# A change to a kernel

A Trainium2 kernel in raw Bass. Each change is traced through the code before it is run; then its result is given, and at the end why.

## The inputs

From the reference program:

~~~python
kernel_name = 'mk_lm_tower_d1_tok_ids512_r4_daef56'
~~~

The reference program's inputs, by name, type and shape:

~~~text
x: int32 [16, 256]
fside_BS_position: float32 [16, 256]
L0_tok_embeddings: float32 [3072, 128]
L0_tok_centers: float32 [3072]
L0_tok_log_variances: float32 [3072]
L0_attn_W_DQ: float32 [128, 64]
L0_attn_W_UQ: float32 [64, 256]
L0_attn_W_QR: float32 [64, 256]
L0_attn_W_DKV: float32 [128, 128]
L0_attn_W_UK: float32 [128, 64]
L0_attn_W_UV: float32 [128, 128]
L0_attn_W_KR: float32 [128, 64]
L0_attn_W_VR: float32 [128, 512]
L0_attn_W_O: float32 [512, 128]
L0_attn_q_ln_w: float32 [64]
L0_attn_kv_ln_w: float32 [128]
L0_attn_q_head_norm_w: float32 [64]
L0_attn_k_head_norm_w: float32 [64]
L0_ffn_w1: float32 [64, 128, 256]
L0_ffn_b1: float32 [64, 256]
L0_ffn_w2: float32 [64, 256, 128]
L0_ffn_b2: float32 [64, 128]
L0_ffn_router_w: float32 [128, 64]
L0_ffn_router_b: float32 [64]
~~~

## The kernel

This version passes the check below. Parts that the changes do not touch are left out, as marked.

~~~python
from contextlib import ExitStack
import numpy as np
import concourse.bass as bass
from concourse import mybir
F32 = mybir.dt.float32
F32R = mybir.dt.float32r
I32 = mybir.dt.int32
ACT = mybir.ActivationFunctionType
ALU = mybir.AluOpType
AX = mybir.AxisListType
P = 128
BATCH, SEQ, DIM = 16, 256, 128
TOKENS = BATCH * SEQ
TILES = TOKENS // P
# ... lines 15 to 18 left out
HEADS, KV, HD, DN, DR = 8, 2, 64, 32, 32
GROUP = HEADS // KV
LQ, LKV = 64, 128
# ... lines 22 to 35 left out
C_Q, C_KV, C_KR, C_COLS = 0, LQ, LQ + LKV, LQ + LKV + KV * DR + DIM
C_RES = C_COLS - DIM
NH = HEADS + KV
def after(eng, sem, value):
    if not isinstance(value, int) or value > 0:
        eng.wait_ge(sem, value)
def hold(eng, sem, value):
    eng.wait_ge(sem, value)
    if not isinstance(value, int):
        eng.nop(nofuse=True)
def chained(eng, sem, done):
    count = [done]
    def link(instruction):
        instruction.then_inc(sem, 1)
        count[0] = count[0] + 1
        hold(eng, sem, count[0])
    return link
def in_pairs(eng, step, n, body=2):
    for t in range(body):
        step(t, t)
    with eng.Fori(1, n // body) as i:
        for b in range(body):
            step(i * body + b, b)
def in_range(t, n):
    return not isinstance(t, int) or 0 <= t < n
# ... lines 61 to 67 left out
        ident = keep("ident", [P, P])
        ones_row = keep("ones_row", [1, P])
        pair_ident = keep("pair_ident", [P, EXPERTS])
        mv = keep("mv", [P, TILES, 2])
# ... lines 72 to 103 left out
                qk = mid.enter_context(nc.sbuf_tensor("qk", [P, TILES, NH, HD], F32))
                v_all = mid.enter_context(nc.sbuf_tensor("v_all", [P, TILES, KV * HD], F32))
                ss = mid.enter_context(nc.sbuf_tensor("ss", [P, TILES, 2], F32))
                hs = mid.enter_context(nc.sbuf_tensor("hs", [P, TILES, NH], F32))
                with ExitStack() as first:
                    c_raw = first.enter_context(nc.sbuf_tensor("c_raw", [P, TILES, C_COLS], F32))
# ... lines 110 to 119 left out
def load_attention(sp, w, loaded, w_dq, w_uq, w_qr, w_dkv, w_uk, w_uv, w_kr, w_vr, w_o, q_ln, kv_ln, q_hn, k_hn,
# ... lines 121 to 125 left out
    half = DR // 2
# ... lines 127 to 144 left out
    for c in range(2):
        at = slice(c * half, (c + 1) * half)
# ... lines 147 to 150 left out
    def sb(name, shape):
        return ctx.enter_context(nc.sbuf_tensor(name, shape, F32))
# ... lines 153 to 161 left out
def setup(nc, tok, pos, centers, logvar, emb, e, ident, pair_ident, ones_row, causal, npos):
    with ExitStack() as ctx:
        def sb(name, shape, dt=F32):
            return ctx.enter_context(nc.sbuf_tensor(name, shape, dt))
        def sem(name):
            return ctx.enter_context(nc.semaphore(name))
# ... lines 168 to 178 left out
        block = ctx.enter_context(nc.Block(name="setup"))
        @block.sync
        def _(sp):
            sp.dma_start(tok_rows[:], tok.rearrange("b (t p) -> (b t) p", p=P)).then_inc(rows_in, 16)
            sp.dma_start(pos_rows[:], pos.rearrange("b (t p) -> (b t) p", p=P)).then_inc(rows_in, 16)
            for to, row in ((e["cent"], centers), (e["neg_prec"], logvar)):
                sp.dma_start(to[:], row.rearrange("(a n) -> a n", a=1).broadcast_to([P, CENTERS])
                             ).then_inc(e["loads"], 16)
            sp.dma_start(e["table"][:], emb.rearrange("(c p) d -> p c d", p=P)).then_inc(e["loads"], 16)
        @block.gpsimd
        def _(pool):
            pool.memset(ident[:], 0.0).then_inc(zeroed, 1)
            pool.memset(causal[:], 0.0).then_inc(zeroed, 1)
            pool.memset(ones_row[:], 1.0).then_inc(zeroed, 1)
            pool.memset(pair_ident[:], 0.0).then_inc(zeroed, 1)
            pool.wait_ge(zeroed, 4)
            pool.affine_select(out=ident[:], in_=ident[:], compare_op=ALU.not_equal, fill=1.0, base=0,
                               pattern=[[-1, P]], channel_multiplier=1).then_inc(masks, 1)
            pool.affine_select(out=pair_ident[:], in_=pair_ident[:], compare_op=ALU.not_equal, fill=1.0, base=0,
                               pattern=[[-1, EXPERTS]], channel_multiplier=1).then_inc(masks, 1)
            pool.wait_ge(masks, 2)
            pool.affine_select(out=pair_ident[:], in_=pair_ident[:], compare_op=ALU.not_equal, fill=1.0,
                               base=-EXPERTS, pattern=[[-1, EXPERTS]], channel_multiplier=1).then_inc(masks, 1)
            pool.affine_select(out=causal[:], in_=causal[:], compare_op=ALU.is_ge, fill=MASKED, base=0,
                               pattern=[[-1, P]], channel_multiplier=1).then_inc(masks, 1)
        @block.vector
        def _(dve):
            dve.wait_ge(rows_in, 32)
            dve.tensor_copy(tok_f[:], tok_rows[:]).then_inc(posf, 1)
            dve.wait_ge(posf, 1)
            dve.scalar_tensor_tensor(out=abs_rows[:], in0=tok_f[:], scalar=CHR_JUMP, in1=pos_rows[:],
                                     op0=ALU.mult, op1=ALU.add).then_inc(abs_ready, 1)
            dve.wait_ge(pos_t, 1)
            dve.tensor_scalar(npos[:], ps_pos[:, 0:TILES], -1.0, None, ALU.mult)
        @block.tensor
        def _(pe):
            pe.wait_ge(masks, 4)
            pe.wait_ge(abs_ready, 1)
            pe.transpose(ps_pos[:, 0:TILES], abs_rows[:], ident[0:TILES, 0:TILES]).then_inc(pos_t, 1)
def embed(nc, e, h, ident, npos, mv, flag, general, load_weights):
# ... lines 219 to 222 left out
    with ExitStack() as ctx:
        def sb(name, shape, dt=F32):
            return ctx.enter_context(nc.sbuf_tensor(kind + name, shape, dt))
        def sem(name):
            return ctx.enter_context(nc.semaphore(kind + name))
# ... lines 228 to 237 left out
        stats = sb("stats", [P, 6])
        mvt = sb("mvt", [P, 2])
# ... lines 240 to 249 left out
        turned = sem("turned")
# ... lines 251 to 255 left out
        block = ctx.enter_context(nc.Block(name=kind + "embed"))
# ... lines 257 to 262 left out
        if load_weights is not None:
            @block.sync
            def _(sp):
                load_weights(sp)
        @block.scalar
        def _(act):
# ... lines 269 to 276 left out
            def copy_out(t):
                if in_range(t, TILES):
                    for k in range(PARTS):
                        act.wait_ge(turned, t * PARTS + (k + 1))
                        after(act, product, t)
                        act.activation(gauss_t[:, k], ps_t[k][:], ACT.Copy).then_inc(copied, 1)
            def step(t, r):
                square(t, r)
                exponential(t - 1, (r - 1) % RING)
                copy_out(t - 3)
            def body(act):
                if not general:
                    act.wait_ge(e["loads"], 48)
                    act.activation(neg_prec[:], neg_prec[:], ACT.Exp, scale=-1.0).then_inc(prec_exp, 1)
# ... lines 291 to 295 left out
        def _(pool):
            def step(t, r):
                pool.wait_ge(squared, t + 1)
                pool.tensor_tensor(z[:, r, :], z[:, r, :], neg_prec[:], ALU.mult).then_inc(z_ready, 1)
            def body(pool):
                if not general:
                    pool.wait_ge(prec, 1)
                in_pairs(pool, step, TILES, RING)
            engine_program(pool, body)
        @block.vector
        def _(dve):
            def quick_select(t, r):
                link = chained(dve, sel_step, t * 6)
# ... lines 309 to 322 left out
                dve.scalar_tensor_tensor(out=gauss[:, r, :], in0=z[:, r, :], scalar=top_b[:, TOPK - 9:TOPK - 8],
                                         in1=gauss[:, r, :], op0=ALU.is_ge, op1=ALU.mult,
                                         accum_out=wsum[:, r:r + 1]).then_inc(chosen, 1)
            def general_select(t, r):
                link = chained(dve, sel_step, t * 5)
# ... lines 328 to 337 left out
            def finish(t, r):
                if not in_range(t, TILES):
                    return
                link = chained(dve, fin_step, t * 4)
# ... lines 342 to 347 left out
                dve.tensor_copy(mv[:, t, :], mvt[:]).then_inc(tile_done, 1)
                hold(dve, tile_done, t + 1)
            def step(t, r):
                (general_select if general else quick_select)(t, r)
                finish(t - 2, (r - 2) % RING)
            def body(dve):
                if not general:
                    dve.memset(ones_col[:], 1.0).then_inc(flag_step, 1)
                    dve.wait_ge(prec_exp, 1)
                    dve.tensor_scalar(neg_prec[:], neg_prec[:], -0.5, None, ALU.mult).then_inc(prec, 1)
# ... lines 358 to 360 left out
                if not general:
                    dve.tensor_reduce(doubts[:], doubt[:], AX.X, ALU.max).then_inc(flag_step, 1)
# ... lines 363 to 366 left out
        def _(pe):
            def step(t, r):
                b = r % 2
                pe.wait_ge(chosen, t + 1)
                for k in range(PARTS):
                    after(pe, copied, (t - 1) * PARTS + (k + 1))
                    for c in range(PC):
                        at = (k * PC + c) * P
                        last = pe.transpose(ps_t[k][:, c, :], gauss[:, r, at:at + P], ident[:])
                    last.then_inc(turned, 1)
                after(pe, tile_done, t - 1)
                for k in range(PARTS):
                    pe.wait_ge(copied, t * PARTS + (k + 1))
                    for c in range(PC):
                        last = pe.matmul(ps_h[:, b, 0:DIM], gauss_t[:, k, c, :], table[:, k * PC + c, :],
                                         start=(k == 0 and c == 0), stop=(k == PARTS - 1 and c == PC - 1))
                last.then_inc(product, 1)
# ... lines 384 to 391 left out
def project(nc, h, ident, w, w_loaded, mv, rstd, c_raw, ss):
    with ExitStack() as ctx:
        def sb(name, shape, dt=F32):
            return ctx.enter_context(nc.sbuf_tensor(name, shape, dt))
        def sem(name):
            return ctx.enter_context(nc.semaphore(name))
        vr_t = sb("vr_t", [P, GROUP, DIM])
        ps_vr = ctx.enter_context(nc.psum_tensor("ps_vr", [P, GROUP, P], F32))
        ps_m = ctx.enter_context(nc.psum_tensor("ps_m", [P, 512], F32))
# ... lines 401 to 410 left out
        ps_c = ctx.enter_context(nc.psum_tensor("ps_c", [P, 2, 512], F32))
# ... lines 412 to 414 left out
        normed = sem("normed")
        turned = sem("p_turned")
# ... lines 417 to 420 left out
        block = ctx.enter_context(nc.Block(name="project"))
        @block.scalar
        def _(act):
            act.wait_ge(var_eps, 1)
            act.activation(root[:], shifted[:], ACT.Sqrt).then_inc(rooted, 1)
            def latents(t, b):
                act.wait_ge(projected, t + 1)
                act.activation(c_raw[:, t, :], ps_c[:, b, 0:C_COLS], ACT.Copy).then_inc(c_copied, 1)
                act.wait_ge(c_copied, t + 1)
                after(act, squared, t)
                act.activation(junk[:, C_Q:C_KV], c_raw[:, t, C_Q:C_KV], ACT.Square, accum_out=ss[:, t, 0:1])
                act.activation(junk[:, C_KV:C_KR], c_raw[:, t, C_KV:C_KR], ACT.Square, accum_out=ss[:, t, 1:2]
                               ).then_inc(squared, 1)
            def step(t, b):
                act.wait_ge(turned, t + 1)
                act.activation(x_t[:, b, :], ps_x[:, b, 0:P], ACT.Copy).then_inc(x_copied, 1)
                if not isinstance(t, int) or t >= 1:
                    latents(t - 1, 1 - b)
            in_pairs(act, step, TILES)
            latents(TILES - 1, 1)
        @block.vector
        def _(dve):
            dve.tensor_scalar(shifted[:], mv[:, :, 1], LN_EPS, None, ALU.add).then_inc(var_eps, 1)
            dve.wait_ge(w_loaded, 16 * LOADS_OF_ATTENTION)
            dve.tensor_scalar(w["q"][:], w["q_in"][:], w["qln"][:, 0:1], None, ALU.mult)
            dve.tensor_scalar(w["kv"][:], w["kv_in"][:], w["kvln"][:, 0:1], None, ALU.mult)
            dve.scalar_tensor_tensor(out=w["k_scale"][:], in0=w["hn"][:, 0:1], scalar=float(HD) ** -0.5,
                                     in1=w["hn"][:, 1:2], op0=ALU.mult, op1=ALU.mult)
# ... lines 449 to 453 left out
            dve.reciprocal(rstd[:], root[:]).then_inc(rstd_ready, 1)
            dve.wait_ge(rstd_ready, 1)
            def add_residual(t):
                dve.wait_ge(c_copied, t + 1)
                dve.tensor_tensor(h[:, t, :], h[:, t, :], c_raw[:, t, C_RES:C_COLS], ALU.add)
            def step(t, b):
                after(dve, turned, t - 1)
                dve.tensor_scalar(xn[:, b, :], h[:, t, :], mv[:, t, 0:1], rstd[:, bass.ds(t, 1)], ALU.subtract,
                                  ALU.mult).then_inc(normed, 1)
                if not isinstance(t, int) or t >= 2:
                    add_residual(t - 2)
            in_pairs(dve, step, TILES)
            add_residual(TILES - 2)
            add_residual(TILES - 1)
        @block.tensor
        def _(pe):
            pe.wait_ge(w_loaded, 16 * LOADS_OF_ATTENTION)
            for j in range(GROUP):
                last = pe.transpose(ps_vr[:, j, :], w["vr_in"][:, j].rearrange("k g d -> k (g d)"), ident[:])
            last.then_inc(vr_turned, 1)
            pe.wait_ge(vr_copied, 1)
            for j in range(GROUP):
                last = pe.matmul(ps_m[:, 0:DIM], vr_t[:, j, :], w["out"][:, j, :], start=(j == 0),
                                 stop=(j == GROUP - 1))
            last.then_inc(m_ready, 1)
            pe.wait_ge(w_ready, 1)
            def product(t, b):
                pe.wait_ge(x_copied, t + 1)
                after(pe, c_copied, t - 1)
                pe.matmul(ps_c[:, b, 0:C_COLS], x_t[:, b, :], w["latent"][:], start=True, stop=True
                          ).then_inc(projected, 1)
            def step(t, b):
                pe.wait_ge(normed, t + 1)
                after(pe, x_copied, t - 1)
                pe.transpose(ps_x[:, b, 0:P], xn[:, b, :], ident[:]).then_inc(turned, 1)
                if not isinstance(t, int) or t >= 1:
                    product(t - 1, 1 - b)
            in_pairs(pe, step, TILES)
            product(TILES - 1, 1)
def heads(nc, ident, w_q, w_kv, cos2, sin2, c_raw, ss, qk, v_all, hs):
    with ExitStack() as ctx:
        def sb(name, shape, dt=F32):
            return ctx.enter_context(nc.sbuf_tensor(name, shape, dt))
        def sem(name):
            return ctx.enter_context(nc.semaphore(name))
        mean_sq = sb("mean_sq", [P, 2, TILES])
        root = sb("h_root", [P, 2, TILES])
        rms = sb("rms", [P, 2, TILES])
        cn = sb("cn", [P, 2, LQ + LKV])
# ... lines 503 to 509 stand in the diff
        mean_ready = sem("mean_ready")
        rooted = sem("h_rooted")
        rms_ready = sem("rms_ready")
        normed = sem("c_normed")
        turned = sem("c_turned")
        c_copied = sem("ct_copied")
# ... lines 516 to 521 stand in the diff
        def _(act):
            act.wait_ge(mean_ready, 2)
            act.activation(root[:], mean_sq[:], ACT.Sqrt).then_inc(rooted, 1)
            def copy_out(t, b):
                act.wait_ge(projected, t + 1)
                act.activation(qk[:, t, 0:HEADS, :], ps_q[:, b, :].rearrange("p (n d) -> p n d", d=HD), ACT.Copy)
                act.activation(qk[:, t, HEADS:NH, 0:DN], ps_kv[:, b, 0:KV * DN].rearrange("p (n d) -> p n d", d=DN),
                               ACT.Copy)
                act.activation(v_all[:, t, :], ps_kv[:, b, KV * DN:KV * (DN + HD)], ACT.Copy)
                act.activation(qk[:, t, HEADS:NH, DN:HD], c_raw[:, t, C_KR:C_RES].rearrange("p (n d) -> p n d", d=DR),
                               ACT.Copy).then_inc(out_copied, 1)
            def step(t, b):
                act.wait_ge(turned, t + 1)
                act.activation(c_t[0:LQ, b, 0:P], ps_ct[0:LQ, b, 0:P], ACT.Copy)
                act.activation(c_t[:, b, P:2 * P], ps_ct[:, b, P:2 * P], ACT.Copy).then_inc(c_copied, 1)
                if not isinstance(t, int) or t >= 1:
                    copy_out(t - 1, 1 - b)
            in_pairs(act, step, TILES)
            copy_out(TILES - 1, 1)
        @block.vector
        def _(dve):
            for k, n in enumerate((LQ, LKV)):
                dve.tensor_scalar(mean_sq[:, k, :], ss[:, :, k], 1.0 / n, RMS_EPS, ALU.mult, ALU.add
                                  ).then_inc(mean_ready, 1)
# ... lines 546 to 574 stand in the diff
                pe.wait_ge(c_copied, t + 1)
                after(pe, out_copied, t - 1)
                pe.matmul(ps_q[:, b, :], c_t[0:LQ, b, 0:P], w_q[:].rearrange("k j g d -> k (j g d)"), start=True,
                          stop=True)
                pe.matmul(ps_kv[:, b, 0:KV * (DN + HD)], c_t[:, b, P:2 * P], w_kv[:], start=True, stop=True
                          ).then_inc(projected, 1)
            def step(t, b):
                pe.wait_ge(normed, t + 1)
                if not isinstance(t, int) or t >= 2:
                    hold(pe, c_copied, t - 1)
                pe.transpose(ps_ct[0:LQ, b, 0:P], cn[:, b, 0:LQ], ident[:])
                pe.transpose(ps_ct[:, b, P:2 * P], cn[:, b, LQ:], ident[:]).then_inc(turned, 1)
                if not isinstance(t, int) or t >= 1:
                    product(t - 1, 1 - b)
            in_pairs(pe, step, TILES)
            product(TILES - 1, 1)
def attend(nc, h, ident, causal, w_out, k_scale, qk, v_all, hs, mv):
    UNITS = 2 * BATCH
    with ExitStack() as ctx:
        def sb(name, shape, dt=F32):
            return ctx.enter_context(nc.sbuf_tensor(name, shape, dt))
        def sem(name):
            return ctx.enter_context(nc.semaphore(name))
        mean_sq = sb("a_mean_sq", [P, TILES, NH])
# ... lines 599 to 611 stand in the diff
        ps_s = ctx.enter_context(nc.psum_tensor("ps_s", [P, HEADS, SEQ], F32))
        ps_p = ctx.enter_context(nc.psum_tensor("ps_p", [P, HEADS, P], F32))
        ps_qy = ctx.enter_context(nc.psum_tensor("ps_qy", [P, GROUP, P], F32))
        ps_ko = ctx.enter_context(nc.psum_tensor("ps_ko", [P, GROUP, P], F32))
        mean_ready = sem("a_mean_ready")
        rooted = sem("a_rooted")
        rms_ready = sem("a_rms_ready")
        qk_normed = sem("qk_normed")
        qk_turned = sem("qk_turned")
        qk_copied = sem("qk_copied")
        scored = sem("scored")
        masked = sem("masked")
# ... lines 624 to 630 stand in the diff
        o_copied = sem("o_copied")
        y_ready = sem("y_ready")
        y_added = sem("y_added")
        mv_step = sem("mv_step")
        block = ctx.enter_context(nc.Block(name="attend"))
# ... lines 636 to 804 stand in the diff
            return ctx.enter_context(nc.sbuf_tensor(name, shape, dt))
        def sem(name):
            return ctx.enter_context(nc.semaphore(name))
        rw = sb("rw", [P, EXPERTS])
        rb = sb("rb", [1, EXPERTS])
        shifted = sb("r_shifted", [P, TILES])
        root = sb("r_root", [P, TILES])
        xn = sb("r_xn", [P, 2, DIM])
        x_s = sb("x_s", [P, 2, P])
        neg_max = sb("r_neg_max", [P, 2, 1])
        e1 = sb("e1", [P, 2, EXPERTS])
        s1 = sb("s1", [P, 2, 1])
        r1 = sb("r1", [P, 2, 1])
        neg_r1 = sb("neg_r1", [P, 2, 1])
        neg_p = sb("neg_p", [P, 2, EXPERTS])
        left = sb("left", [P, EXPERTS])
        low = sb("low", [P, 8])
        e2 = sb("e2", [P, 2, EXPERTS])
        top = sb("top", [P, EXPERTS])
        s2 = sb("s2", [P, 1])
        r2 = sb("r2", [P, 1])
        c_hi = sb("c_hi", [P, EXPERTS], F32R)
        c_pair = sb("c_pair", [P, 2, 2 * EXPERTS])
        ps_x = ctx.enter_context(nc.psum_tensor("r_ps_x", [P, 2, 512], F32))
        ps_l = ctx.enter_context(nc.psum_tensor("ps_l", [P, 2, 512], F32))
        ps_c = ctx.enter_context(nc.psum_tensor("r_ps_c", [P, 2, 512], F32))
# ... lines 831 to 834 left out
        normed = sem("r_normed")
        turned = sem("r_turned")
# ... lines 837 to 840 left out
        max_ready = sem("r_max_ready")
# ... lines 842 to 848 left out
        block = ctx.enter_context(nc.Block(name="route"))
        def cols(t):
            return bass.ds(t * P, P)
        @block.sync
        def _(sp):
            sp.dma_start(rw[:], router_rev).then_inc(loads, 16)
            sp.dma_start(rb[:], router_b_rev.rearrange("(a n) -> a n", a=1)).then_inc(loads, 16)
        @block.scalar
        def _(act):
            act.wait_ge(var_eps, 1)
            act.activation(root[:], shifted[:], ACT.Sqrt).then_inc(rooted, 1)
            def copy_x(t, b):
                act.wait_ge(turned, t + 1)
                after(act, x_used, t - 1)
                act.activation(x_s[:, b, :], ps_x[:, b, 0:P], ACT.Copy).then_inc(x_copied, 1)
                act.activation(x_hi[:, cols(t)], ps_x[:, b, 0:P], ACT.Copy).then_inc(hi_ready, 1)
            def first_exp(t, b):
                act.wait_ge(max_ready, t + 1)
                act.activation(e1[:, b, :], ps_l[:, b, 0:EXPERTS], ACT.Exp, bias=neg_max[:, b, :],
                               accum_out=s1[:, b, :]).then_inc(exp_one, 1)
            def second_exp(t, b):
                act.wait_ge(probs, t + 1)
                act.activation(e2[:, b, :], neg_p[:, b, :], ACT.Exp, bias=neg_r1[:, b, :], scale=-1.0
                               ).then_inc(exp_two, 1)
            def copy_pair(t, b):
                act.wait_ge(pair_turned, t + 1)
                act.activation(comb_t[:, cols(t)], ps_c[:, b, 0:P], ACT.Copy).then_inc(pair_copied, 1)
            def step(t, b):
                copy_x(t, b)
                if not isinstance(t, int) or t >= 2:
                    copy_pair(t - 2, b)
                first_exp(t, b)
                second_exp(t, b)
# ... lines 882 to 885 left out
        def _(pool):
            def step(t, b):
                pool.wait_ge(hi_ready, t + 1)
                pool.tensor_tensor(x_lo[:, cols(t)], x_s[:, b, :], x_hi[:, cols(t)].bitcast(F32), ALU.subtract
                                   ).then_inc(x_used, 1)
            in_pairs(pool, step, TILES)
        @block.vector
        def _(dve):
            dve.tensor_scalar(shifted[:], mv[:, :, 1], LN_EPS, None, ALU.add).then_inc(var_eps, 1)
            dve.wait_ge(rooted, 1)
            dve.reciprocal(rstd[:], root[:]).then_inc(rstd_ready, 1)
            dve.wait_ge(rstd_ready, 1)
            def norm(t, b):
                after(dve, turned, t - 1)
                dve.tensor_scalar(xn[:, b, :], h[:, t, :], mv[:, t, 0:1], rstd[:, bass.ds(t, 1)], ALU.subtract,
                                  ALU.mult).then_inc(normed, 1)
            def probabilities(t, b):
                dve.wait_ge(logits, t + 1)
                dve.tensor_reduce(neg_max[:, b, :], ps_l[:, b, 0:EXPERTS], AX.X, ALU.max, negate=True
                                  ).then_inc(max_ready, 1)
                dve.wait_ge(exp_one, t + 1)
            def choose(t, b):
                link = chained(dve, top_step, t * STEPS)
# ... lines 909 to 930 left out
            STEPS = 1 + 2 * 3 + 1 + 3
            norm(0, 0)
            def step(t, b):
                probabilities(t, b)
                choose(t, b)
# ... lines 936 to 946 left out
        def _(pe):
# ... lines 948 to 953 left out
            def turn_pair(t, b):
                pe.wait_ge(pair_ready, t + 1)
                after(pe, pair_copied, t - 1)
                pe.transpose(ps_c[:, b, 0:P], c_pair[:, b, :], ident[:]).then_inc(pair_turned, 1)
            def step(t, r):
                b = r % 2
                pe.wait_ge(normed, t + 1)
                after(pe, hi_ready, t - 1)
                pe.transpose(ps_x[:, b, 0:P], xn[:, b, :], ident[:]).then_inc(turned, 1)
                logit(t, b)
                if not isinstance(t, int) or t >= 2:
                    turn_pair(t - 2, b)
# ... lines 966 to 968 left out
def experts(nc, h, ident, pair_ident, x_hi, x_lo, comb_t, w1, b1, w2, b2_rev, out):
    LAG = 4
    STEPS = 2 * EXPERTS
    RING = LAG
    BODY = 2 * WRING
    ROUNDS = EXPERTS // WRING
    HC = HIDDEN // P
    with ExitStack() as ctx:
        def sb(name, shape, dt=F32):
            return ctx.enter_context(nc.sbuf_tensor(name, shape, dt))
        def sem(name):
            return ctx.enter_context(nc.semaphore(name))
# ... lines 981 to 995 left out
        ps_h = ctx.enter_context(nc.psum_tensor("f_ps_h", [P, 2, HC, GT], F32))
        ps_c = ctx.enter_context(nc.psum_tensor("f_ps_c", [P, 2, GT], F32))
# ... lines 998 to 1012 left out
        y_added = sem("f_y_added")
        stored = sem("stored")
        block = ctx.enter_context(nc.Block(name="experts"))
        y_tokens = out.rearrange("b s d -> (b s) d").rearrange("(w t p) d -> w p t d", w=SWEEPS, p=P)
        @block.sync
        def _(sp):
# ... lines 1019 to 1025 left out
            def store(w):
                sp.wait_ge(y_added, w + 2)
# ... lines 1028 to 1043 left out
        def _(pool):
# ... lines 1045 to 1063 left out
        def _(act):
            def gelu(S, e, r):
                hold(act, hidden, S + 1)
                for c in range(HC):
                    last = act.activation(act_out[:, r % 2, c, :], ps_h[:, r % 2, c, :], ACT.Gelu,
                                          bias=b1_t[:, c, bass.ds(e, 1)])
# ... lines 1070 to 1091 left out
        def _(dve):
# ... lines 1093 to 1099 left out
            def scale(S, r, reuse):
# ... lines 1101 to 1111 left out
            with dve.Fori(0, SWEEPS) as w:
# ... lines 1113 to 1123 left out
                for g in range(2):
                    dve.wait_ge(y_turned, w * 2 + (g + 1))
                    last = dve.tensor_tensor(y[:, g * GT // P:(g + 1) * GT // P, :],
# ... lines 1127 to 1130 left out
        def _(pe):
            pe.wait_ge(stored, 16)
            for c in range(HC):
                last = pe.transpose(ps_h[:, 0, 0, c * EXPERTS:(c + 1) * EXPERTS], b1_rows[:, c * P:(c + 1) * P],
# ... lines 1135 to 1139 left out
            def first(S, e, w, r, reuse):
# ... lines 1141 to 1146 left out
                for c in range(HC):
                    at = slice(c * P, (c + 1) * P)
                    pe.matmul(ps_h[:, g, c, :], w_hi[:, k, 0, at], x_hi[:, tokens(w, g)], start=True, stop=False)
                    pe.matmul(ps_h[:, g, c, :], w_hi[:, k, 0, at], x_lo[:, tokens(w, g)], start=False, stop=False)
                    last = pe.matmul(ps_h[:, g, c, :], w_lo[:, k, 0, at], x_hi[:, tokens(w, g)], start=False,
                                     stop=True)
                last.then_inc(hidden, 1)
            def second(S, r, last_step):
                g, k, slot = r % 2, r // 2, r % RING
                pe.wait_ge(lo_ready, S + 1)
                for c in range(HC):
                    at = slice(c * P, (c + 1) * P)
                    pe.matmul(ps_y[:, g, :], w_hi[:, k, 1, at], s_hi[:, slot, c, :], start=False, stop=False)
                    pe.matmul(ps_y[:, g, :], w_hi[:, k, 1, at], s_lo[:, slot, c, :], start=False, stop=False)
                    last = pe.matmul(ps_y[:, g, :], w_lo[:, k, 1, at], s_hi[:, slot, c, :], start=False,
                                     stop=last_step and c == HC - 1)
                last.then_inc(summed, 1)
            with pe.Fori(0, SWEEPS) as w:
# ... lines 1165 to 1173 left out
                with pe.Fori(1, STEPS // BODY) as i:
                    for r in range(BODY):
                        at = start + i * BODY
# ... lines 1177 to 1189 left out
    half = DR // 2
    inv_freq = 1.0 / 500000.0 ** (np.arange(0, DR, 2, dtype=np.float32) / DR)
    freqs = np.outer(np.arange(SEQ, dtype=np.float32), inv_freq)
    cos, sin = np.cos(freqs).astype(np.float32), np.sin(freqs).astype(np.float32)
# ... lines 1194 to 1221 left out
~~~

## The check

Each version is built for the chip and then run in the instruction-level simulator with its race detector on. The run must end, and the outputs must be finite and agree with the reference within bounds. A version can fail by a data race, a semaphore race, a deadlock, NaN or inf, wrong values, a read of memory that it has not written, or a refusal by the build. The simulator fills memory that was never written with NaN and refuses most reads of bytes that still belong to an earlier tile.

## Change 1, to the kernel above

~~~diff
--- before.py
+++ after.py
@@ -503,7 +503,7 @@
         c_t = sb("c_t", [P, 2, 2 * P])
         turned_cos = sb("turned_cos", [P, NH, DR])
         turned_sin = sb("turned_sin", [P, NH, DR])
-        sq = sb("sq", [P, NH, HD])
+        sq = sb("sq", [P, 2, NH, HD])
         ps_ct = ctx.enter_context(nc.psum_tensor("ps_ct", [P, 2, 512], F32))
         ps_q = ctx.enter_context(nc.psum_tensor("ps_q", [P, 2, 512], F32))
         ps_kv = ctx.enter_context(nc.psum_tensor("ps_kv", [P, 2, 512], F32))
@@ -516,6 +516,9 @@
         projected = sem("qkv_projected")
         out_copied = sem("qkv_copied")
         rope_step = sem("rope_step")
+        roped = sem("roped")
+        squares = sem("squares")
+        head_sums = sem("head_sums")
         block = ctx.enter_context(nc.Block(name="heads"))
         half = DR // 2
         @block.scalar
@@ -546,29 +549,45 @@
             dve.wait_ge(rooted, 1)
             dve.reciprocal(rms[:], root[:]).then_inc(rms_ready, 1)
             dve.wait_ge(rms_ready, 1)
+            def cn_of(t, b):
+                if in_range(t, TILES):
+                    after(dve, turned, t - 1)
+                    dve.tensor_scalar(cn[:, b, 0:LQ], c_raw[:, t, C_Q:C_KV], rms[:, 0, bass.ds(t, 1)], None, ALU.mult)
+                    dve.tensor_scalar(cn[:, b, LQ:], c_raw[:, t, C_KV:C_KR], rms[:, 1, bass.ds(t, 1)], None, ALU.mult
+                                      ).then_inc(normed, 1)
             def rope(t, b):
-                dve.wait_ge(out_copied, t + 1)
-                link = chained(dve, rope_step, t * 3)
-                x = qk[:, t, :, DN:HD]
-                cos = cos2[:, b:b + 1, :].broadcast_to([P, NH, DR])
-                sin = sin2[:, b:b + 1, :].broadcast_to([P, NH, DR])
-                dve.tensor_tensor(turned_cos[:], x, cos, ALU.mult)
-                dve.tensor_tensor(turned_sin[:, :, 0:half], qk[:, t, :, DN + half:HD], sin[:, :, 0:half], ALU.mult)
-                link(dve.tensor_tensor(turned_sin[:, :, half:DR], qk[:, t, :, DN:DN + half], sin[:, :, half:DR],
-                                       ALU.mult))
-                link(dve.tensor_tensor(x, turned_cos[:], turned_sin[:], ALU.add))
-                link(dve.tensor_tensor(sq[:], qk[:, t], qk[:, t], ALU.mult))
-                dve.tensor_reduce(hs[:, t, :], sq[:], AX.X, ALU.add)
+                if in_range(t, TILES):
+                    dve.wait_ge(out_copied, t + 1)
+                    link = chained(dve, rope_step, t)
+                    x = qk[:, t, :, DN:HD]
+                    cos = cos2[:, b:b + 1, :].broadcast_to([P, NH, DR])
+                    sin = sin2[:, b:b + 1, :].broadcast_to([P, NH, DR])
+                    if not isinstance(t, int) or t >= 1:
+                        hold(dve, roped, t)
+                    dve.tensor_tensor(turned_sin[:, :, 0:half], qk[:, t, :, DN + half:HD], sin[:, :, 0:half],
+                                      ALU.mult)
+                    dve.tensor_tensor(turned_sin[:, :, half:DR], qk[:, t, :, DN:DN + half], sin[:, :, half:DR],
+                                      ALU.mult)
+                    link(dve.tensor_tensor(turned_cos[:], x, cos, ALU.mult))
+                    dve.tensor_tensor(x, turned_cos[:], turned_sin[:], ALU.add).then_inc(roped, 1)
+            def sum_up(t, b):
+                if in_range(t, TILES):
+                    dve.wait_ge(squares, t + 1)
+                    dve.tensor_reduce(hs[:, t, :], sq[:, b], AX.X, ALU.add).then_inc(head_sums, 1)
+            def step(t, r):
+                cn_of(t, r % 2)
+                rope(t - 2, r % 2)
+                sum_up(t - 3, (r - 3) % 2)
+            in_pairs(dve, step, TILES, 4)
+            for t in range(TILES, TILES + 3):
+                step(t, t)
+        @block.gpsimd
+        def _(pool):
             def step(t, b):
-                after(dve, turned, t - 1)
-                dve.tensor_scalar(cn[:, b, 0:LQ], c_raw[:, t, C_Q:C_KV], rms[:, 0, bass.ds(t, 1)], None, ALU.mult)
-                dve.tensor_scalar(cn[:, b, LQ:], c_raw[:, t, C_KV:C_KR], rms[:, 1, bass.ds(t, 1)], None, ALU.mult
-                                  ).then_inc(normed, 1)
-                if not isinstance(t, int) or t >= 2:
-                    rope(t - 2, b)
-            in_pairs(dve, step, TILES)
-            rope(TILES - 2, 0)
-            rope(TILES - 1, 1)
+                pool.wait_ge(roped, t + 1)
+                after(pool, head_sums, t - 1)
+                pool.tensor_tensor(sq[:, b], qk[:, t], qk[:, t], ALU.mult).then_inc(squares, 1)
+            in_pairs(pool, step, TILES)
         @block.tensor
         def _(pe):
             def product(t, b):
@@ -599,13 +618,14 @@
         rms = sb("a_rms", [P, TILES, NH])
         qkn = sb("qkn", [P, 2, NH, HD])
         v_s = sb("v_s", [P, 2, 2, KV * HD])
-        q_t = sb("q_t", [P, GROUP, P])
+        q_t = sb("q_t", [P, 2, GROUP, P])
         k_t = sb("k_t", [P, 2, SEQ])
         sm = sb("sm", [P, 4, HEADS, SEQ])
         neg_max = sb("neg_max", [P, 4, HEADS])
         rowsum = sb("rowsum", [P, 4, HEADS])
         rinv = sb("rinv", [P, 4, HEADS])
         p_t = sb("p_t", [P, 2, HEADS, P])
+        o_n = sb("o_n", [P, GROUP, KV, HD])
         o_t = sb("o_t", [P, GROUP, P])
         stats = sb("a_stats", [P, 6])
         mvt = sb("a_mvt", [P, 2])
@@ -624,7 +644,9 @@
         max_ready = sem("max_ready")
         exp_done = sem("exp_done")
         rinv_ready = sem("rinv_ready")
-        weights_ready = sem("weights_ready")
+        v_ready = sem("v_ready")
+        o_normed = sem("o_normed")
+        o_turned = sem("o_turned")
         p_turned = sem("p_turned")
         p_copied = sem("p_copied")
         mixed = sem("mixed")
@@ -636,169 +658,175 @@
         def blocks_before(u, r):
             whole = u // 2 if isinstance(u, int) else (u - r % 2) // 2
             return whole * 3 + r % 2
+        def all_steps(eng, step):
+            in_pairs(eng, step, UNITS - 4, 4)
+            for u in range(UNITS - 4, UNITS + 3):
+                step(u, u % 4)
         @block.scalar
         def _(act):
             act.wait_ge(mean_ready, 1)
             act.activation(mean_sq[:], mean_sq[:], ACT.Sqrt).then_inc(rooted, 1)
             def copy_qk(u, r):
-                q, s = r % 2, r // 2 % 2
-                act.wait_ge(qk_turned, u + 1)
-                act.activation(q_t[:], ps_qy[:], ACT.Copy)
-                act.activation(k_t[:, s, q * P:(q + 1) * P], ps_ko[:, 0, :], ACT.Copy, scale=k_scale[:, 0:1]
-                               ).then_inc(qk_copied, 1)
+                if in_range(u, UNITS):
+                    q, s = r % 2, r // 2 % 2
+                    act.wait_ge(qk_turned, u + 1)
+                    act.activation(q_t[:, q], ps_qy[:], ACT.Copy)
+                    act.activation(k_t[:, s, q * P:(q + 1) * P], ps_ko[:, 0, :], ACT.Copy, scale=k_scale[:, 0:1]
+                                   ).then_inc(qk_copied, 1)
+            def copy_p(u, r, k):
+                if in_range(u, UNITS):
+                    act.wait_ge(p_turned, blocks_before(u, r) + k + 1)
+                    act.activation(p_t[:, k], ps_p[:], ACT.Copy).then_inc(p_copied, 1)
             def copy_o(u):
-                act.wait_ge(mixed, u + 1)
-                act.activation(o_t[:], ps_ko[:], ACT.Copy).then_inc(o_copied, 1)
+                if in_range(u, UNITS):
+                    act.wait_ge(o_turned, u + 1)
+                    act.activation(o_t[:], ps_qy[:], ACT.Copy).then_inc(o_copied, 1)
             def exps(u, r):
-                keys = (r % 2 + 1) * P
-                act.wait_ge(max_ready, u + 1)
-                for n in range(HEADS):
-                    last = act.activation(sm[:, r, n, 0:keys], sm[:, r, n, 0:keys], ACT.Exp,
-                                          bias=neg_max[:, r, n:n + 1], accum_out=rowsum[:, r, n:n + 1])
-                last.then_inc(exp_done, 1)
+                if in_range(u, UNITS):
+                    keys = (r % 2 + 1) * P
+                    act.wait_ge(max_ready, u + 1)
+                    for n in range(HEADS):
+                        last = act.activation(sm[:, r, n, 0:keys], sm[:, r, n, 0:keys], ACT.Exp,
+                                              bias=neg_max[:, r, n:n + 1], accum_out=rowsum[:, r, n:n + 1])
+                    last.then_inc(exp_done, 1)
             def step(u, r):
-                copy_qk(u, r)
-                if not isinstance(u, int) or u >= 2:
-                    copy_o(u - 2)
-                exps(u, r)
-            in_pairs(act, step, UNITS, 4)
-            copy_o(UNITS - 2)
-            copy_o(UNITS - 1)
+                copy_o(u - 3)
+                copy_p(u - 2, (r - 2) % 4, 0)
+                copy_qk(u + 1, (r + 1) % 4)
+                if r % 2:
+                    copy_p(u - 2, (r - 2) % 4, 1)
+                exps(u - 1, (r - 1) % 4)
+            copy_qk(0, 0)
+            all_steps(act, step)
         @block.gpsimd
         def _(pool):
             pool.wait_ge(rms_ready, 1)
-            def norm_qk(u, r):
+            def step(u, r):
                 q, s = r % 2, r // 2 % 2
                 after(pool, qk_turned, u - 1)
                 pool.tensor_tensor(qkn[:, q], qk[:, u], rms[:, bass.ds(u, 1), :].rearrange("p a n -> p (a n)")
-                                   .unsqueeze(2).broadcast_to([P, NH, HD]), ALU.mult)
+                                   .unsqueeze(2).broadcast_to([P, NH, HD]), ALU.mult).then_inc(qk_normed, 1)
                 after(pool, mixed, u - 2 - q)
-                pool.tensor_copy(v_s[:, s, q, :], v_all[:, u, :]).then_inc(qk_normed, 1)
-            def norm_weights(u, r):
-                keys = (r % 2 + 1) * P
-                pool.wait_ge(rinv_ready, u + 1)
-                pool.tensor_tensor(sm[:, r, :, 0:keys], sm[:, r, :, 0:keys],
-                                   rinv[:, r, :].unsqueeze(2).broadcast_to([P, HEADS, keys]), ALU.mult
-                                   ).then_inc(weights_ready, 1)
-            def step(u, r):
-                norm_qk(u, r)
-                if not isinstance(u, int) or u >= 1:
-                    norm_weights(u - 1, (r - 1) % 4)
+                pool.tensor_copy(v_s[:, s, q, :], v_all[:, u, :]).then_inc(v_ready, 1)
             in_pairs(pool, step, UNITS, 4)
-            norm_weights(UNITS - 1, 3)
         @block.vector
         def _(dve):
             dve.tensor_scalar(mean_sq[:], hs[:], 1.0 / HD, RMS_EPS, ALU.mult, ALU.add).then_inc(mean_ready, 1)
             dve.wait_ge(rooted, 1)
             dve.reciprocal(rms[:], mean_sq[:]).then_inc(rms_ready, 1)
-            def copy_p(u, r, block_count, k):
-                dve.wait_ge(p_turned, block_count + 1)
-                dve.tensor_copy(p_t[:, k], ps_p[:]).then_inc(p_copied, 1)
-            def invert(u, r):
-                dve.wait_ge(exp_done, u + 1)
-                dve.reciprocal(rinv[:, r, :], rowsum[:, r, :]).then_inc(rinv_ready, 1)
+            def add_y(u):
+                if in_range(u, UNITS):
+                    dve.wait_ge(y_ready, u + 1)
+                    dve.tensor_tensor(h[:, u, :], h[:, u, :], ps_ko[:, 0, :], ALU.add).then_inc(y_added, 1)
             def mask(u, r):
-                q = r % 2
-                dve.wait_ge(scored, u + 1)
-                if q:
-                    dve.tensor_copy(sm[:, r, :, 0:P], ps_s[:, :, 0:P])
-                dve.tensor_tensor(sm[:, r, :, q * P:(q + 1) * P], ps_s[:, :, q * P:(q + 1) * P],
-                                  causal[:].unsqueeze(1).broadcast_to([P, HEADS, P]), ALU.add).then_inc(masked, 1)
-                dve.wait_ge(masked, u + 1)
-                dve.tensor_reduce(neg_max[:, r, :], sm[:, r, :, 0:(q + 1) * P], AX.X, ALU.max, negate=True
-                                  ).then_inc(max_ready, 1)
-            def add_y(u):
-                link = chained(dve, mv_step, u * 2)
-                dve.wait_ge(y_ready, u + 1)
-                dve.tensor_tensor(h[:, u, :], h[:, u, :], ps_qy[:, 0, :], ALU.add).then_inc(y_added, 1)
-                hold(dve, y_added, u + 1)
-                link(dve.bn_stats(stats[:], h[:, u, :]))
-                link(dve.bn_aggr(mvt[:], stats[:]))
-                dve.tensor_copy(mv[:, u, :], mvt[:])
+                if in_range(u, UNITS):
+                    q = r % 2
+                    dve.wait_ge(scored, u + 1)
+                    if q:
+                        dve.tensor_copy(sm[:, r, :, 0:P], ps_s[:, :, 0:P])
+                    dve.tensor_tensor(sm[:, r, :, q * P:(q + 1) * P], ps_s[:, :, q * P:(q + 1) * P],
+                                      causal[:].unsqueeze(1).broadcast_to([P, HEADS, P]), ALU.add
+                                      ).then_inc(masked, 1)
+                    dve.wait_ge(masked, u + 1)
+                    dve.tensor_reduce(neg_max[:, r, :], sm[:, r, :, 0:(q + 1) * P], AX.X, ALU.max, negate=True
+                                      ).then_inc(max_ready, 1)
+            def norm_o(u, r):
+                if in_range(u, UNITS):
+                    dve.wait_ge(exp_done, u + 1)
+                    dve.reciprocal(rinv[:, r, :], rowsum[:, r, :]).then_inc(rinv_ready, 1)
+                    hold(dve, rinv_ready, u + 1)
+                    dve.wait_ge(mixed, u + 1)
+                    dve.tensor_tensor(o_n[:].rearrange("p j g d -> p g j d"),
+                                      ps_ko[:].rearrange("p a b -> p (a b)").rearrange("p (g j d) -> p g j d", g=KV,
+                                                                                       j=GROUP),
+                                      rinv[:, r, :].rearrange("p (g j) -> p g j", g=KV).unsqueeze(3)
+                                      .broadcast_to([P, KV, GROUP, HD]), ALU.mult).then_inc(o_normed, 1)
+            def statistics(u):
+                if in_range(u, UNITS):
+                    link = chained(dve, mv_step, u * 3)
+                    hold(dve, y_added, u + 1)
+                    link(dve.bn_stats(stats[:], h[:, u, :]))
+                    link(dve.bn_aggr(mvt[:], stats[:]))
+                    link(dve.tensor_copy(mv[:, u, :], mvt[:]))
             def step(u, r):
-                old = not isinstance(u, int) or u >= 2
-                if old:
-                    first = blocks_before(u - 2, r)
-                    copy_p(u - 2, r, first, 0)
-                if not isinstance(u, int) or u >= 1:
-                    invert(u - 1, (r - 1) % 4)
-                if old and r % 2:
-                    copy_p(u - 2, r, first + 1, 1)
-                mask(u, r)
-                if old:
-                    add_y(u - 2)
-            in_pairs(dve, step, UNITS, 4)
-            copy_p(UNITS - 2, 2, blocks_before(UNITS - 2, 0), 0)
-            invert(UNITS - 1, 3)
-            add_y(UNITS - 2)
-            for k in range(2):
-                copy_p(UNITS - 1, 3, blocks_before(UNITS - 1, 1) + k, k)
-            add_y(UNITS - 1)
+                add_y(u - 3)
+                mask(u - 1, (r - 1) % 4)
+                statistics(u - 3)
+                norm_o(u - 2, (r - 2) % 4)
+            all_steps(dve, step)
         @block.tensor
         def _(pe):
-            def turn_p(u, r, count, k):
-                if k == 0:
-                    pe.wait_ge(weights_ready, u + 1)
-                after(pe, p_copied, count)
-                for n in range(HEADS):
-                    last = pe.transpose(ps_p[:, n, :], sm[:, r, n, k * P:(k + 1) * P], ident[:])
-                last.then_inc(p_turned, 1)
+            def project_out(u):
+                if in_range(u, UNITS):
+                    pe.wait_ge(o_copied, u + 1)
+                    for j in range(GROUP):
+                        last = pe.matmul(ps_ko[:, 0, :], o_t[:, j, :], w_out[:, j, :], start=(j == 0),
+                                         stop=(j == GROUP - 1))
+                    last.then_inc(y_ready, 1)
+            def turn_p(u, r, k):
+                if in_range(u, UNITS):
+                    if k == 0:
+                        pe.wait_ge(exp_done, u + 1)
+                    after(pe, p_copied, blocks_before(u, r) + k)
+                    for n in range(HEADS):
+                        last = pe.transpose(ps_p[:, n, :], sm[:, r, n, k * P:(k + 1) * P], ident[:])
+                    last.then_inc(p_turned, 1)
             def turn_qk(u, r):
-                q = r % 2
-                pe.wait_ge(qk_normed, u + 1)
-                after(pe, y_added, u - 2)
-                after(pe, o_copied, u - 2)
-                for j in range(GROUP):
-                    pe.transpose(ps_qy[:, j, :], qkn[:, q, KV * j:KV * (j + 1), :].rearrange("p n d -> p (n d)"),
-                                 ident[:])
-                pe.transpose(ps_ko[:, 0, :], qkn[:, q, HEADS:NH, :].rearrange("p n d -> p (n d)"), ident[:]
-                             ).then_inc(qk_turned, 1)
-            def mix(u, r, count):
-                q, s = r % 2, r // 2 % 2
-                pe.wait_ge(p_copied, count + q + 1)
-                for g in range(KV):
-                    for k in range(q + 1):
-                        last = pe.matmul(ps_ko[g * HD:(g + 1) * HD, :, :], v_s[:, s, k, g * HD:(g + 1) * HD],
-                                         p_t[:, k, g * GROUP:(g + 1) * GROUP, :], start=(k == 0), stop=(k == q))
-                last.then_inc(mixed, 1)
+                if in_range(u, UNITS):
+                    q = r % 2
+                    pe.wait_ge(qk_normed, u + 1)
+                    if isinstance(u, int):
+                        after(pe, qk_copied, u)
+                    after(pe, y_added, u - 3)
+                    for j in range(GROUP):
+                        pe.transpose(ps_qy[:, j, :], qkn[:, q, KV * j:KV * (j + 1), :].rearrange("p n d -> p (n d)"),
+                                     ident[:])
+                    pe.transpose(ps_ko[:, 0, :], qkn[:, q, HEADS:NH, :].rearrange("p n d -> p (n d)"), ident[:]
+                                 ).then_inc(qk_turned, 1)
+            def mix(u, r, turning):
+                if in_range(u, UNITS):
+                    q, s = r % 2, r // 2 % 2
+                    if turning:
+                        pe.wait_ge(qk_copied, u + 4)
+                    else:
+                        pe.wait_ge(y_added, u)
+                    pe.wait_ge(v_ready, u + 1)
+                    pe.wait_ge(p_copied, blocks_before(u, r) + q + 1)
+                    for n in range(HEADS):
+                        at = slice(n // GROUP * HD, (n // GROUP + 1) * HD)
+                        for k in range(q + 1):
+                            last = pe.matmul(ps_o[:, n, :], p_t[:, k, n, :], v_s[:, s, k, at], start=(k == 0),
+                                             stop=(k == q))
+                    last.then_inc(mixed, 1)
             def score(u, r):
-                q, s = r % 2, r // 2 % 2
-                pe.wait_ge(qk_copied, u + 1)
-                after(pe, masked, u)
-                for j in range(GROUP):
-                    for g in range(KV):
-                        at = slice(g * HD, (g + 1) * HD)
-                        last = pe.matmul(ps_s[:, g * GROUP + j, 0:(q + 1) * P], q_t[at, j, :],
-                                         k_t[at, s, 0:(q + 1) * P], start=True, stop=True)
-                last.then_inc(scored, 1)
-            def project_out(u):
-                pe.wait_ge(o_copied, u + 1)
-                for j in range(GROUP):
-                    last = pe.matmul(ps_qy[:, 0, :], o_t[:, j, :], w_out[:, j, :], start=(j == 0),
-                                     stop=(j == GROUP - 1))
-                last.then_inc(y_ready, 1)
+                if in_range(u, UNITS):
+                    q, s = r % 2, r // 2 % 2
+                    pe.wait_ge(qk_copied, u + 1)
+                    after(pe, masked, u)
+                    for j in range(GROUP):
+                        for g in range(KV):
+                            at = slice(g * HD, (g + 1) * HD)
+                            last = pe.matmul(ps_s[:, g * GROUP + j, 0:(q + 1) * P], q_t[at, q, j, :],
+                                             k_t[at, s, 0:(q + 1) * P], start=True, stop=True)
+                    last.then_inc(scored, 1)
+            def turn_o(u):
+                if in_range(u, UNITS):
+                    pe.wait_ge(o_normed, u + 1)
+                    for j in range(GROUP):
+                        last = pe.transpose(ps_qy[:, j, :], o_n[:, j].rearrange("p g d -> p (g d)"), ident[:])
+                    last.then_inc(o_turned, 1)
             def step(u, r):
-                old = not isinstance(u, int) or u >= 2
-                if old:
-                    first = blocks_before(u - 2, r)
-                    turn_p(u - 2, (r - 2) % 4, first, 0)
-                turn_qk(u, r)
-                if old and r % 2:
-                    turn_p(u - 2, (r - 2) % 4, first + 1, 1)
-                if old:
-                    pe.wait_ge(qk_copied, u + 1)
-                    mix(u - 2, (r - 2) % 4, first)
+                project_out(u - 3)
+                turn_p(u - 2, (r - 2) % 4, 0)
+                turn_qk(u + 1, (r + 1) % 4)
+                if r % 2:
+                    turn_p(u - 2, (r - 2) % 4, 1)
+                mix(u - 2, (r - 2) % 4, in_range(u + 1, UNITS))
                 score(u, r)
-                if old:
-                    project_out(u - 2)
-            in_pairs(pe, step, UNITS, 4)
-            for u in (UNITS - 2, UNITS - 1):
-                for k in range(u % 2 + 1):
-                    turn_p(u, u % 4, blocks_before(u, u) + k, k)
-                after(pe, o_copied, u)
-                mix(u, u % 4, blocks_before(u, u))
-                after(pe, y_added, u)
-                project_out(u)
+                turn_o(u - 2)
+            ps_o = ps_ko[:].rearrange("p a b -> p (a b)").rearrange("p (n d) -> p n d", d=HD)
+            turn_qk(0, 0)
+            all_steps(pe, step)
 def route(nc, h, ident, ones_row, router_rev, router_b_rev, mv, rstd, x_hi, x_lo, comb_t):
     with ExitStack() as ctx:
         def sb(name, shape, dt=F32):
~~~

### Trace

1. Hunks in order.
- heads: `sq` gains a 2-slot axis, from 2560 to 5120 bytes per partition.
- heads: new semaphores `roped`, `squares`, `head_sums`.
- heads DVE: the body is unrolled 4-fold into `cn_of(t)`, `rope(t-2)`, `sum_up(t-3)`, with three tail steps. The square moves to a new gpsimd block.
- attend: `q_t` gets two slots (+2048 bytes) and `o_n` is new (2048 bytes).
- attend: `weights_ready` goes; `v_ready`, `o_normed`, `o_turned` come.
- attend: all engine programs are rewritten. `ps_ko` now carries k transposes, mixed output and projection; `ps_qy` carries q transposes and o transposes. ACT copies `ps_p`, and DVE normalises after mixing.

2. Heads, DVE indices. TILES = 16*256/128 = 32. Four Python steps are followed by `Fori(1, 8)` covering t = 4..31, then t = 32, 33, 34. At t = 32: `cn_of` is out of range, `rope(30, 0)`, `sum_up(29, 1)`. At 33: `rope(31, 1)`, `sum_up(30, 0)`. At 34: `rope(32)` is skipped and `sum_up(31, 1)` runs. Inside the loop at r = 0, t = 4, `sum_up(1, (0-3)%2 = 1)` is right. Slot parity always equals tile parity.

3. Is `turned_sin` overwritten while the previous add still reads it? `hold(dve, roped, t)` asks for t increments, so add t-1 is complete. Both `turned_sin` writes precede `turned_cos` on DVE, whose queue the Trainium skill calls strict FIFO. `link` then waits for `rope_step` = t+1, one increment per tile with base `t`, before the add reads all three results. The counts agree.

4. The Pool square. It waits `roped >= t+1`; that add came after DVE's wait on `out_copied >= t+1`, so ACT's writes of `qk[:, t]` are ordered too. `sq[:, b]` is reused from tile t-2, and `after(pool, head_sums, t - 1)` requires `sum_up(t-2)`. `sum_up(t-3)` in DVE step t needs Pool tile t-3, hence `roped` t-2, given in DVE step t-1. No cycle. Operands are SBUF only, legal for GpSimd.

5. Heads progress against PE. `rope(t-2)` needs `out_copied >= t-1`, from ACT's `copy_out(t-2)` in its step t-1. That needs `turned >= t`, from `cn_of(t-1)`, already issued. This closes.

6. Attend, loop ranges. UNITS = 32; `in_pairs` with 28 covers 0..27, then Python covers 28..34. Loop values of `u+1` reach 28 and of `u-3` start at 1, so the always-true `in_range` on expressions does no harm. `project_out(31)`, `add_y(31)` and `copy_o(31)` all fall at u = 34. `norm_o(31)` and `turn_o(31)` fall at 33.

7. Bank `ps_qy`: does `turn_qk(u+1)` overwrite unread data? Inside the loop the wait on `qk_copied` disappears, since it is under `isinstance(u, int)`. PE step u-1 ran `mix(u-3)` with `pe.wait_ge(qk_copied, u + 4)`, which is value u+1 and covers `copy_qk(u)`. `turn_o(u-3)` then wrote the bank, and `project_out(u-3)` waits `o_copied >= u-2` first in step u. Both earlier readers are closed. First loop trip, u = 4: step 3's `mix(1)` waited 5, meaning `copy_qk(4)` is finished.

8. Bank `ps_ko`, a middle trip, u = 10.
- `project_out(7)` overwrites what `norm_o(7)` read; `turn_o(7)` in step 9 waited for `o_normed >= 8`.
- `turn_qk(11)` waits `y_added >= 8`, which is `add_y(7)`.
- `mix(8)` waits `qk_copied >= 12`, which is `copy_qk(11)`.
- At the end, u = 31, `mix(29)` waits `y_added >= 29`, which is `add_y(28)`; u = 32 waits 30, u = 33 waits 31.
Every handover of the bank carries a completion wait, so no two engines meet there.

9. Does the cross-engine order deadlock? At step u:
- ACT's `copy_o(u-3)` needs `turn_o(u-3)` from PE step u-1, releasing PE's `project_out(u-3)`.
- DVE's `add_y(u-3)` releases `turn_qk(u+1)`.
- `copy_p` and `copy_qk` release `mix(u-2)`.
- DVE's `mask(u-1)` needs `scored >= u` from step u-1 and releases `score(u)`.
- `norm_o(u-2)` needs `exp_done >= u-1` (ACT step u-1) and `mixed >= u-1`; it releases `turn_o(u-2)`.
Each wait points back in the chain. Start: ACT's `copy_qk(0, 0)` stands ahead of its steps, and PE's `turn_qk(0, 0)` likewise.

10. `p_t` and `sm`. Block counts are 3 per pair: unit 4 waits `p_turned >= 7`, unit 5 waits 8 and 9. `copy_p(u, k)` overwrites a buffer read by `mix(u-1)`, but it follows `turn_p(u)`, issued on PE after that mix; the Trainium skill says matmuls complete in program order. `sm` slot r is rewritten by `mask(u+4)` after `scored >= u+5`, later on PE than `turn_p(u)`. `rowsum` is rewritten only after `max_ready`, which DVE posts after the older reciprocal.

11. `q_t`, `k_t`, `o_n`, `o_t`. `copy_qk(u+1)` writes the `q_t` slot of `score(u-1)`, issued before `turn_qk(u+1)`. The `k_t` pair slot returns after four units. `norm_o(u+1)` waits `mixed >= u+2`, behind `turn_o(u)` on PE. `copy_o(u+1)` waits `o_turned`, behind `project_out(u)`. All have an ordered successor.

12. Pool in attend. `v_s` slot [s, q] is reused four units later. For q = 0 its last reader is mix u-3, needing `mixed >= u-2`; for q = 1 it is mix u-4, needing u-3. `after(pool, mixed, u - 2 - q)` states both. `qk_normed` is now posted before that wait, so PE's early `turn_qk(u+1)` is not held. `pe.wait_ge(v_ready, u + 1)` covers both blocks of an odd unit.

13. Values. `mix` gives p_t^T v = [query, d] in `ps_o[:, n, :]`, with n = g*GROUP+j as in `score`. Groups are opened one after another in the bank; a later `start` clears bits, not finished data, as the Trainium skill states for PSUM. `norm_o` maps (g j d) onto `o_n` (j g d) with `rinv` as (g j). `turn_o` gives (g d) partitions per j, matching `w_out[:, j, :]`. Division after mixing is algebraically the old result.

14. Operand legality. `norm_o` has one PSUM input and three free dimensions; its output steps are 64, 128, 1. The vector page gives that operation three 3-D patterns, with partitions counted separately, so it fits. `ps_o` is assigned before `all_steps` calls `mix`. The space growth is small.

15. `statistics`: three links per unit, base `u * 3`, with `hold(dve, y_added, u + 1)` before reading `h`. `stats` and `mvt` are both drained by the third link. Consistent.

16. Forecast: no fault was found. The riskiest access is the loop's `turn_qk` write to `ps_qy` without its own copy wait, closed by `pe.wait_ge(qk_copied, u + 4)` in the previous step together with `pe.wait_ge(o_copied, u + 1)` in `project_out`. The remaining doubt is a builder limit on the three-dimensional operand or on loop registers. The version should pass.

Verdict before the run: it passes the check (chance of passing: 88 in 100).

### Result

The version passed the check.

## Why change 1 passed

A near version failed with a data race:

~~~text
PsumBankConflict: PSUM bank conflict (core 0): PE WRITE(ps_qy) and the earlier Activation READ(ps_qy) both use PSUM bank 6, partitions 0-31, and nothing orders them: the earlier instruction is Activation instruction #453 and engine PE is only synchronized with Activation instructions through #452.
Prior Instruction I-3198 : ACT Activation wait:S[qk_turned]>=1 out=[dt.float32@q_t_set:[[1024, 128], [1, 512]]] in=[dt.float32@ps_qy_set:[[512, 128], [1, 512]], 0, 1, 0] func=ActivationFunctionType.Copy 
[cut]
~~~

From that version to this one:

~~~diff
--- before.py
+++ after.py
@@ -776,4 +776,6 @@
                     q = r % 2
                     pe.wait_ge(qk_normed, u + 1)
+                    if isinstance(u, int):
+                        after(pe, qk_copied, u)
                     after(pe, y_added, u - 3)
                     for j in range(GROUP):
~~~

The weak place is PE's start-up in `attend`. `turn_qk(0, 0)` fills `ps_qy`, and step 0 then calls `turn_qk(1, 1)`, which writes the same bank again. In between, `project_out(-3)` and `turn_p(-2)` are out of range, and the step's first other wait on `qk_copied` is in `score(0, 0)`, after the write. Without the added lines, nothing orders that write behind ACT's `act.activation(q_t[:, q], ps_qy[:], ACT.Copy)`.

The near version's message shows this. The prior instruction waits `S[qk_turned]>=1` and copies `ps_qy` to `q_t`, so it is `copy_qk(0, 0)`; the cut text leaves the PE write unnamed, but it must be `turn_qk(1)`, since `score(0, 0)` right after it waits for that copy and so covers every later PE write. `after(pe, qk_copied, u)` asks 1 there and 2 for `turn_qk(2)`, where the earlier `score(0, 0)` waited for only 1. It asks 3 for `turn_qk(3)`, but there `turn_p(0)` has already waited `exp_done >= 1`, and ACT runs `exps(0)` after `copy_qk(2)`, so that write is ordered without it.

From `turn_qk(4)` on, `pe.wait_ge(qk_copied, u + 4)` in the preceding step's `mix` already gives the order, so the loop can omit the wait. The rule, from the message and the Trainium skill's page "PSUM — Partial Sum Buffer", is that two engines' accesses to one bank and quadrant must be ordered. The hazard on a chip is not run.

The trace in hindsight. The forecast was right. Step 7 came nearest: it follows `ps_qy` through the loop and its first trip, `u = 4`, correctly, but never runs steps 0 and 1, where only `after(pe, qk_copied, u)` orders the write. Step 16 accordingly names the loop's write as riskiest and credits `mix`'s wait, while in steps 0 and 1 no `mix` runs, and in step 2 `mix(0)` follows the write. The pass settles step 16's doubt about the operand and loop registers for the build. No step leaned on a left-out line.

To carry over. When a pipelined loop takes its bank-reuse order from a later stage of the preceding step, run the unrolled first steps, where that stage is out of range, and find the explicit wait that replaces it.
